# A change to a kernel

A Trainium2 kernel in Tile for eight cores. Each change is traced through the code before it is run; then its result is given, and at the end why.

## The inputs

From the reference program:

~~~python
kernel_name = 'mk_decoder_preln_d1_seqx_r4_9ad3fe'
~~~

The reference program's inputs, by name, type and shape, before any split over the cores:

~~~text
x: bfloat16 [16, 128, 256]
ctx_1024: bfloat16 [16, 128, 256]
L0_attn_latent_w: bfloat16 [256, 72]
L0_attn_latent_b: bfloat16 [72]
L0_attn_Wd_w: bfloat16 [16, 256, 72]
L0_attn_Wd_b: bfloat16 [16, 72]
L0_attn_out_w: bfloat16 [1152, 256]
L0_attn_out_b: bfloat16 [256]
L0_xattn_w: bfloat16 [1, 1, 256]
L0_xattn_u: bfloat16 [1, 1, 256]
L0_ffn_router_w: bfloat16 [8, 256]
L0_ffn_w_gate: bfloat16 [8, 512, 256]
L0_ffn_w_up: bfloat16 [8, 512, 256]
L0_ffn_w_down: bfloat16 [8, 256, 512]
~~~

## The kernel

This version passes the check below.

~~~python
from contextlib import ExitStack
import concourse.bass as bass
import concourse.tile as tile
from concourse import mybir
F32 = mybir.dt.float32
BF = mybir.dt.bfloat16
ACT = mybir.ActivationFunctionType
ALU = mybir.AluOpType
AX = mybir.AxisListType
RANKS = [list(range(8))]
CORES = ("core_a", "core_b", "hbm")
NEG = -1.0e30
SEG = 129
NS = 4 * SEG
def input_shard_spec():
    return {
        "x": (CORES, None, None),
        "ctx_1024": (CORES, None, None),
        "L0_ffn_w_gate": (CORES, None, None),
        "L0_ffn_w_up": (CORES, None, None),
        "L0_ffn_w_down": (CORES, None, None),
    }
def kernel(tc, ins, outs):
    nc = tc.nc
    V, S, G, T = nc.vector, nc.scalar, nc.gpsimd, nc.tensor
    out = outs[0]
    x, ctx = ins["x"], ins["ctx_1024"]
    es = ExitStack()
    cp = es.enter_context(tc.sbuf_pool(name="cp", bufs=1))
    wk = es.enter_context(tc.sbuf_pool(name="wk", bufs=2))
    pt = es.enter_context(tc.psum_pool(name="pt", bufs=1))
    pm = es.enter_context(tc.psum_pool(name="pm", bufs=3))
    def mmt(shape, nm, b, dt=F32):
        return pm.tile(shape, dt, name=nm, tag=f"mm{b}")
    def tpt(shape, nm, b, dt=BF):
        return pt.tile(shape, dt, name=nm, tag=f"tp{b}")
    xs = cp.tile([128, 2, 256], BF, name="xs")
    nc.sync.dma_start(out=xs[:], in_=x.rearrange("b t c -> t b c"))
    latw = cp.tile([128, 2, 72], BF, name="latw")
    nc.scalar.dma_start(out=latw[:], in_=ins["L0_attn_latent_w"].rearrange("(k p) l -> p k l", p=128))
    cs = cp.tile([128, 2, 256], BF, name="cs")
    nc.scalar.dma_start(out=cs[:], in_=ctx.rearrange("b t c -> t b c"))
    WL = 16 * 72 + 56
    wd = cp.tile([128, 2, WL], BF, name="wd")
    wu_c = cp.tile([128, 2, 2], BF, name="wu_c")
    latb_b = cp.tile([128, 72], BF, name="latb_b")
    latb_c = cp.tile([72, 1], BF, name="latb_c")
    wdb_c = cp.tile([128, 16], BF, name="wdb_c")
    V.memset(wdb_c[:], 0.0)
    outb_b = cp.tile([128, 256], BF, name="outb_b")
    rw_s = cp.tile([8, 256], BF, name="rw_s")
    wg_s = cp.tile([128, 2, 2, 256], BF, name="wg_s")
    wu_s = cp.tile([128, 2, 2, 256], BF, name="wu_s")
    wd_s = cp.tile([128, 2, 512], BF, name="wd_s")
    with nc.allow_non_contiguous_dma(reason="tiny"):
        nc.scalar.dma_start(out=latb_b[:], in_=ins["L0_attn_latent_b"].rearrange("(o l) -> o l", o=1).to_broadcast([128, 72]))
        nc.sync.dma_start(out=wu_c[:, 0], in_=ins["L0_xattn_w"].rearrange("a b (k p) -> p (a b k)", p=128))
        nc.sync.dma_start(out=wu_c[:, 1], in_=ins["L0_xattn_u"].rearrange("a b (k p) -> p (a b k)", p=128))
        nc.scalar.dma_start(out=outb_b[:], in_=ins["L0_attn_out_b"].rearrange("(o l) -> o l", o=1).to_broadcast([128, 256]))
        nc.sync.dma_start(out=latb_c[:], in_=ins["L0_attn_latent_b"].rearrange("(l o) -> l o", o=1))
        for hh in range(2):
            for k in range(2):
                nc.sync.dma_start(out=wd[:, k, hh * 576:(hh + 1) * 576].rearrange("p (h l) -> p h l", l=72),
                                  in_=ins["L0_attn_Wd_w"][hh * 8:(hh + 1) * 8, k * 128:(k + 1) * 128, :].rearrange("h p l -> p h l"))
            if hh == 0:
                nc.scalar.dma_start(out=wdb_c[0:72], in_=ins["L0_attn_Wd_b"].rearrange("h l -> l h"))
        nc.sync.dma_start(out=wg_s[:], in_=ins["L0_ffn_w_gate"].rearrange("e (b p j) h -> p (e b) j h", b=2, j=2))
        nc.sync.dma_start(out=wu_s[:], in_=ins["L0_ffn_w_up"].rearrange("e (b p j) h -> p (e b) j h", b=2, j=2))
        nc.sync.dma_start(out=wd_s[:], in_=ins["L0_ffn_w_down"].rearrange("e (hh p) f -> p (e hh) f", p=128))
        nc.sync.dma_start(out=rw_s[:], in_=ins["L0_ffn_router_w"][:, :])
    outw = cp.tile([128, 9, 256], BF, name="outw")
    nc.sync.dma_start(out=outw[:], in_=ins["L0_attn_out_w"].rearrange("(j p) c -> p j c", p=128))
    identf = cp.tile([128, 128], F32, name="identf")
    G.memset(identf[:], 0.0)
    G.affine_select(out=identf[:], in_=identf[:], compare_op=ALU.not_equal, fill=1.0, base=0,
                    pattern=[[-1, 128]], channel_multiplier=1)
    ident = cp.tile([128, 128], BF, name="ident")
    V.tensor_copy(ident[:], identf[:])
    zer = cp.tile([128, 512], BF, name="zer")
    V.memset(zer[:], 0.0)
    warm = mmt([128, 512], "warm", 0)
    for _ in range(12):
        T.matmul(warm[:], zer[:, 0:128], zer[:], start=True, stop=True)
    S.activation(zer[:, 0:1], warm[:, 0:1], ACT.Tanh)
    V.memset(wd[:, :, 1152:WL], 0.0)
    iota8 = cp.tile([128, 8], F32, name="iota8")
    for e in range(8):
        G.memset(iota8[:, e:e + 1], float(e))
    mhalf = cp.tile([128, 1], F32, name="mhalf")
    G.memset(mhalf[:], -0.5)
    kv = cp.tile([128, 2, 73], BF, name="kv")
    V.memset(kv[:, :, 72:73], 1.0)
    def ln_stats(src, nm, half=False):
        st = wk.tile([128, 6], F32, name="st_" + nm, tag="st_" + nm)
        V.bn_stats(st[:], src)
        mv = wk.tile([128, 2], F32, name="mv_" + nm, tag="mv_" + nm)
        V.bn_aggr(mv[:], st[:])
        rs = wk.tile([128, 1], F32, name="rs_" + nm, tag="rs_" + nm)
        ve = wk.tile([128, 1], F32, name="ve_" + nm, tag="ve_" + nm)
        if half:
            V.tensor_scalar(out=ve[:], in0=mv[:, 1:2], scalar1=4.0, scalar2=4e-5, op0=ALU.mult, op1=ALU.add)
        else:
            V.tensor_scalar(out=ve[:], in0=mv[:, 1:2], scalar1=1e-5, scalar2=None, op0=ALU.add)
        G.tensor_tensor(out=rs[:], in0=ve[:], in1=mhalf[:], op=ALU.pow)
        return mv, rs
    xn = cp.tile([128, 2, 256], BF, name="xn")
    xnT = cp.tile([128, 2, 256], BF, name="xnT")
    tp = tpt([128, 2, 2, 128], "tpx", 0)
    for b in range(2):
        mv, rs = ln_stats(xs[:, b], f"a{b}")
        V.tensor_scalar(out=xn[:, b], in0=xs[:, b], scalar1=mv[:, 0:1], scalar2=rs[:], op0=ALU.subtract, op1=ALU.mult)
        for k in range(2):
            T.transpose(tp[:, k, b], xn[:, b, k * 128:(k + 1) * 128], ident[:])
    V.tensor_copy(xnT[:].rearrange("p k t -> p (k t)"), tp[:].rearrange("p k b t -> p (k b t)"))
    kT = cp.tile([128, 256], BF, name="kT")
    G.memset(kT[:], 0.0)
    Q = cp.tile([128, 2, NS + 1], F32, name="Q")
    Ed = cp.tile([128, 2, NS + 1], F32, name="Ed")
    for tl in (Q, Ed):
        for k in range(2):
            V.memset(tl[:, k, 0:NS].rearrange("p (s t) -> p s t", t=SEG)[:, :, 0:1], 0.0)
            V.memset(tl[:, k, NS:NS + 1], 0.0)
    ewc = cp.tile([128, 4], F32, name="ewc")
    vT = cp.tile([128, 2, 2, 128], BF, name="vT")
    Fw = cp.tile([128, 2, NS + 1], F32, name="Fw")
    Bw = cp.tile([128, 2, NS + 1], F32, name="Bw")
    AB = cp.tile([128, 2, 2, 2, 128], F32, name="AB")
    qT = cp.tile([128, 16, 256], BF, name="qT")
    mine = cp.tile([128, 1536], F32, name="mine")
    allw = cp.tile([128, 3, 8, 512], F32, name="allw")
    m1f = cp.tile([128, 4, 128], BF, name="m1f")
    sel = cp.tile([128, 8, 128], BF, name="sel")
    xb = cp.tile([128, 2, 256], F32, name="xb")
    every = cp.tile([128, 2, 8, 256], BF, name="every")
    wkvT = cp.tile([128, 2, 2, 128], BF, name="wkvT")
    wkv = cp.tile([128, 2, 256], F32, name="wkv")
    x2 = cp.tile([128, 2, 256], F32, name="x2")
    hT = cp.tile([128, 2, 2, 128], BF, name="hT")
    rwT = cp.tile([128, 2, 8], BF, name="rwT")
    wp = cp.tile([128, 2, 8], F32, name="wp")
    both = [slice(b * 128, (b + 1) * 128) for b in range(2)]
    per = lambda s, n, d=BF: [cp.tile(s, d, name=f"{n}{b}") for b in range(2)]
    nmx = per([128, 16], "nmx")
    nmT = per([128, 2, 128], "nmT")
    for b in range(2):
        V.memset(nmT[b][:], 0.0)
    at = per([128, 16, 128], "at")
    z = per([128, 16, 72], "z")
    zT = per([128, 9, 128], "zT")
    x1 = per([128, 256], "x1", F32)
    gate = per([128, 256], "gate", F32)
    dummy = cp.tile([128, 1], BF, name="dummy")
    def latents():
        ps = mmt([128, 512], "ps_kT", 0)
        for k in range(2):
            T.matmul(ps[0:72, 0:256], latw[:, k], xnT[:, k], start=(k == 0), stop=(k == 1))
        S.activation(kT[0:72], ps[0:72, 0:256], ACT.Identity, bias=latb_c[:])
        ps = mmt([128, 2, 72], "ps_kv", 1)
        for b in range(2):
            for k in range(2):
                T.matmul(ps[:, b], xnT[:, k, both[b]], latw[:, k], start=(k == 0), stop=(k == 1))
        V.tensor_tensor(out=kv[:, :, 0:72], in0=ps[:], in1=latb_b[:].unsqueeze(1).to_broadcast([128, 2, 72]), op=ALU.add)
    def ctx_terms():
        S.activation(ewc[:], wu_c[:].rearrange("p a k -> p (a k)"), ACT.Exp)
        for k in range(2):
            G.tensor_copy(Ed[:, k, 0:NS].rearrange("p (s t) -> p s t", t=SEG)[:, :, 1:SEG],
                          ewc[:, k:k + 1].unsqueeze(2).to_broadcast([128, 4, 128]))
        S.copy(vT[:], tpc[:])
        for k in range(2):
            qv = Q[:, k, 0:NS].rearrange("p (a b t) -> p a b t", a=2, b=2)
            S.activation(qv[:, 1, :, 1:SEG], vT[:, k], ACT.Exp)
            G.tensor_tensor(out=qv[:, 0, :, 1:SEG], in0=qv[:, 1, :, 1:SEG], in1=vT[:, k], op=ALU.mult)
    def scan(k, back):
        sl = slice(NS, 0, -1) if back else slice(0, NS)
        V.tensor_tensor_scan(out=(Bw if back else Fw)[:, k, sl], data0=Ed[:, k, sl], data1=Q[:, k, sl],
                             initial=0.0, op0=ALU.mult, op1=ALU.add)
    def ctx_sums(k):
        fv, bv = [t[:, k, o:o + NS].rearrange("p (s t) -> p s t", t=SEG)[:, :, o:o + 128] for t, o in ((Fw, 0), (Bw, 1))]
        G.tensor_tensor(out=AB[:, k].rearrange("p a b t -> p (a b) t"), in0=fv, in1=bv, op=ALU.add)
    def ctx_now(k):
        abv = AB[:, k].rearrange("p a b t -> p (a b) t")
        V.scalar_tensor_tensor(out=abv, in0=Q[:, k, 0:NS].rearrange("p (s t) -> p s t", t=SEG)[:, :, 1:SEG],
                               scalar=ewc[:, 2 + k:3 + k], in1=abv, op0=ALU.mult, op1=ALU.add)
    def ctx_div(b, k):
        V.reciprocal(AB[:, k, 1, b], AB[:, k, 1, b])
        G.tensor_tensor(out=wkvT[:, k, b], in0=AB[:, k, 0, b], in1=AB[:, k, 1, b], op=ALU.mult)
    def ctx_back(b):
        tp = tpt([128, 2, 128], "tpk", b)
        for k in range(2):
            T.transpose(tp[:, k], wkvT[:, k, b], ident[:])
        S.mul(wkv[:, b], tp[:].rearrange("p k t -> p (k t)"), 0.5)
    def queries(hp):
        ps = mmt([128, 2, 256], "ps_q", hp % 2)
        for i in range(2):
            h = 2 * hp + i
            for k in range(2):
                T.matmul(ps[:, i], wd[:, k, h * 72:h * 72 + 128], xnT[:, k], start=(k == 0), stop=(k == 1))
        for i in range(2):
            S.activation(qT[:, 2 * hp + i], ps[:, i], ACT.Identity, bias=wdb_c[:, 2 * hp + i:2 * hp + i + 1])
    def flip(n, copy):
        ps = mmt([128, 4, 128], "ps_w", 1)
        if n < 2:
            sv = (wg_s, wu_s)[n][:].rearrange("p b j h -> p (b j h)").bitcast(F32).rearrange("p (q h) -> p q h", h=128)
            for q in range(4):
                T.transpose(ps[:, q], sv[:, q], identf[:])
        else:
            sv = wd_s[:].rearrange("p a f -> p (a f)").bitcast(F32).rearrange("p (a b q) -> p a b q", a=2, b=2)
            for b in range(2):
                for hh in range(2):
                    T.transpose(ps[:, b * 2 + hh], sv[:, hh, b], identf[:])
        copy(mine[:, n * 512:(n + 1) * 512], ps[:].rearrange("p q h -> p (q h)"))
        inc = cc.remote_dma_broadcast_einops(allw[:, n], mine[:, n * 512:(n + 1) * 512], remote_sem=cc.sems[n],
                                             repeat="R p f -> S p R f")
        cc.wait_inc(cc.sems[n], inc, acquire=[allw[:, n]])
    def router_weights():
        tp = tpt([128, 2, 8], "tpr", 1)
        for j in range(2):
            T.transpose(tp[:, j], rw_s[:].rearrange("e (p j) -> e j p", j=2)[:, j], ident[0:8, 0:8])
        S.copy(rwT[:], tp[:])
    def masks():
        G.affine_select(out=m1f[:], in_=zer[:].rearrange("p (a b) -> p a b", a=4), compare_op=ALU.is_ge, fill=NEG, base=0,
                        pattern=[[0, 4], [-1, 128]], channel_multiplier=1)
    def late_consts():
        G.tensor_copy(sel[:], ident[:, 0:8].unsqueeze(2).to_broadcast([128, 8, 128]))
        G.tensor_tensor(out=xb[:], in0=xs[:], in1=outb_b[:].unsqueeze(1).to_broadcast([128, 2, 256]), op=ALU.add)
    def rowmax(b, g):
        ps = mmt([128, 4, 128], "ps_s", b)
        T.matmul(ps[:], ident[:], m1f[:], start=True, stop=False)
        for i in range(4):
            T.matmul(ps[:, i], qT[:, 4 * g + i, both[b]], kT[:, both[b]], start=False, stop=(i == 3))
        V.tensor_reduce(out=nmx[b][:, 4 * g:4 * g + 4], in_=ps[:], axis=AX.X, op=ALU.max, negate=True)
    def maxT(b, hh):
        tpm = tpt([8, 128], "tpm", b)
        T.transpose(tpm[:], nmx[b][:, 8 * hh:8 * hh + 8], ident[:])
        V.tensor_copy(nmT[b][0:8, hh], tpm[:])
    def soft(b, g):
        ps = mmt([128, 4, 128], "ps_t", b)
        T.matmul(ps[:], kT[:, both[b]], qT[:, 4 * g:4 * g + 4, both[b]], start=True, stop=False)
        for i in range(4):
            T.matmul(ps[:, i], sel[:, (4 * g + i) % 8], nmT[b][:, g // 2], start=False, stop=(i == 3))
        a = at[b][:, 4 * g:4 * g + 4]
        S.activation(a, ps[:], ACT.Exp, scale=0.25)
        G.affine_select(out=a, in_=a, compare_op=ALU.is_ge, fill=0.0, base=0, pattern=[[0, 4], [1, 128]], channel_multiplier=-1)
    def values(b, g):
        ps = mmt([128, 4, 73], "ps_y", b)
        for i in range(4):
            T.matmul(ps[:, i], at[b][:, 4 * g + i], kv[:, b], start=True, stop=True)
        rc = wk.tile([128, 4], F32, name="rc", tag=f"rc{b}")
        V.reciprocal(rc[:], ps[:, :, 72])
        V.tensor_tensor(out=z[b][:, 4 * g:4 * g + 4], in0=ps[:, :, 0:72], in1=rc[:].unsqueeze(2).to_broadcast([128, 4, 72]), op=ALU.mult)
    def turn(b, j0, nj):
        tpz = tpt([128, 5, 128], "tpz", b)
        zf = z[b][:].rearrange("p h l -> p (h l)")
        for j in range(nj):
            T.transpose(tpz[:, j], zf[:, (j0 + j) * 128:(j0 + j + 1) * 128], ident[:])
        S.copy(zT[b][:, j0:j0 + nj], tpz[:, 0:nj])
    def project(b):
        ps = mmt([128, 512], "ps_o", b)
        for j in range(9):
            T.matmul(ps[:, 0:256], zT[b][:, j], outw[:, j], start=(j == 0), stop=(j == 8))
        V.tensor_tensor(out=x1[b][:], in0=ps[:, 0:256], in1=xb[:, b], op=ALU.add)
    mst = {}
    def mix_stats(b):
        mst[b] = ln_stats(x1[b][:], f"b{b}", half=True)
    def mix_gate(b):
        mv, rs = mst[b]
        sb = wk.tile([128, 1], F32, name="sb", tag=f"sb{b}")
        V.scalar_tensor_tensor(out=sb[:], in0=mv[:, 0:1], scalar=-1.0, in1=rs[:], op0=ALU.mult, op1=ALU.mult)
        S.activation(gate[b][:], x1[b][:], ACT.Tanh, scale=rs[:], bias=sb[:])
    def mix_add(b):
        V.scalar_tensor_tensor(out=gate[b][:], in0=gate[b][:], scalar=1.0, in1=wkv[:, b], op0=ALU.add, op1=ALU.mult)
        V.tensor_tensor(out=x2[:, b], in0=x1[b][:], in1=gate[b][:], op=ALU.add)
        mst[b] = ln_stats(x2[:, b], f"c{b}")
    def mix_norm(b):
        mv, rs = mst[b]
        hb = wk.tile([128, 256], BF, name="hb", tag=f"hb{b}")
        V.tensor_scalar(out=hb[:], in0=x2[:, b], scalar1=mv[:, 0:1], scalar2=rs[:], op0=ALU.subtract, op1=ALU.mult)
        tph = tpt([128, 2, 128], "tph", b)
        for j in range(2):
            T.transpose(tph[:, j], hb[:].rearrange("t (p j) -> t j p", j=2)[:, j], ident[:])
        V.tensor_copy(hT[:, b], tph[:])
    def route(b):
        sm = lambda n, s=(128, 8): wk.tile(list(s), F32, name=n, tag=f"{n}{b}")
        psl = mmt([128, 512], "ps_l", b)
        for j in range(2):
            T.matmul(psl[:, 0:8], hT[:, b, j], rwT[:, j], start=(j == 0), stop=(j == 1))
        lg = sm("lg")
        V.tensor_copy(lg[:], psl[:, 0:8])
        top = sm("top")
        V.max(top[:], lg[:])
        idx = wk.tile([128, 8], mybir.dt.uint32, name="idx", tag=f"idx{b}")
        V.max_index(idx[:], top[:], lg[:])
        idf = sm("idf", (128, 2))
        V.tensor_copy(idf[:], idx[:, 0:2])
        two = (128, 2, 8)
        lg2 = lg[:].unsqueeze(1).to_broadcast([128, 2, 8])
        top2 = top[:, 0:2].unsqueeze(2).to_broadcast([128, 2, 8])
        df, fa, oh = sm("df", two), sm("fa", two), sm("oh", two)
        V.tensor_tensor(out=df[:], in0=lg2, in1=top2, op=ALU.subtract)
        ab = sm("ab")
        V.scalar_tensor_tensor(out=ab[:], in0=lg[:], scalar=-1.0, in1=lg[:], op0=ALU.mult, op1=ALU.max)
        V.tensor_tensor(out=fa[:], in0=ab[:].unsqueeze(1).to_broadcast([128, 2, 8]), in1=top2, op=ALU.max)
        V.tensor_tensor(out=oh[:], in0=iota8[:].unsqueeze(1).to_broadcast([128, 2, 8]),
                        in1=idf[:].unsqueeze(2).to_broadcast([128, 2, 8]), op=ALU.is_equal)
        th, ed = sm("th", two), sm("ed", two)
        V.tensor_scalar(out=ed[:], in0=df[:], scalar1=0.0, scalar2=None, op0=ALU.min)
        S.activation(th[:], ed[:], ACT.Tanh, scale=0.5)
        V.tensor_scalar(out=ed[:], in0=th[:], scalar1=-1.0, scalar2=1.0, op0=ALU.mult, op1=ALU.add)
        V.reciprocal(ed[:], ed[:])
        V.scalar_tensor_tensor(out=ed[:], in0=th[:], scalar=1.0, in1=ed[:], op0=ALU.add, op1=ALU.mult)
        V.scalar_tensor_tensor(out=fa[:], in0=fa[:], scalar=0.02, in1=df[:], op0=ALU.mult, op1=ALU.add)
        V.scalar_tensor_tensor(out=fa[:, 1], in0=oh[:, 0], scalar=NEG, in1=fa[:, 1], op0=ALU.mult, op1=ALU.add)
        V.scalar_tensor_tensor(out=fa[:], in0=fa[:], scalar=0.0, in1=ed[:], op0=ALU.is_ge, op1=ALU.mult)
        den = sm("den", (128, 2))
        V.tensor_reduce(out=den[:], in_=fa[:], axis=AX.X, op=ALU.add)
        V.reciprocal(den[:], den[:])
        w = wp[:, b]
        V.tensor_scalar(out=w, in0=oh[:, 0], scalar1=den[:, 0:1], scalar2=None, op0=ALU.mult)
        V.scalar_tensor_tensor(out=w, in0=oh[:, 1], scalar=den[:, 1:2], in1=w, op0=ALU.mult, op1=ALU.add)
    def expert(b, d, ob):
        wgT, wuT = [allw[:, n, d].bitcast(BF).rearrange("p (b j f h) -> p b j f h", b=2, j=2, h=2) for n in range(2)]
        wdT = allw[:, 2, d].bitcast(BF).rearrange("p (b h j) -> p b h j", b=2, j=2)
        aT = wk.tile([128, 2, 2, 128], BF, name="aT", tag=f"aT{b}")
        for c in range(2):
            pg = mmt([128, 2, 2, 128], "ps_g", b)
            for i, w in enumerate((wgT, wuT)):
                for j in range(2):
                    for k in range(2):
                        T.matmul(pg[:, i, j], w[:, c, j, :, k], hT[:, b, k], start=(k == 0), stop=(k == 1))
            sg = wk.tile([128, 2, 128], BF, name="sg", tag=f"sg{b}")
            S.activation(sg[:], pg[:, 0], ACT.Silu)
            V.tensor_tensor(out=aT[:, c], in0=pg[:, 1], in1=sg[:], op=ALU.mult)
        py = tpt([128, 256], "ps_y2", b, F32)
        for c in range(2):
            for j in range(2):
                T.matmul(py[:], aT[:, c, j], wdT[:, c, :, j], start=(c + j == 0), stop=(c + j == 2))
        V.scalar_tensor_tensor(out=x2[:, b] if d < 7 else ob[:], in0=py[:], scalar=wp[:, b, d:d + 1], in1=x2[:, b], op0=ALU.mult, op1=ALU.add)
    def finish(b, ob):
        with tc.collective(replica_groups=RANKS, shared_outs=[every[:, b]], sems=1, stream=f"o{b}") as cc:
            inc = cc.remote_dma_broadcast_einops(every[:, b], ob[:], remote_sem=cc.sems[0], repeat="R p f -> S p R f")
            cc.wait_inc(cc.sems[0], inc, acquire=[every[:, b]])
        ov = out.rearrange("(r b) t c -> b t r c", b=2)[b]
        for i in range(2):
            (nc.sync if i % 2 else nc.scalar).dma_start(out=ov[:, 4 * i:4 * i + 4], in_=every[:, b, 4 * i:4 * i + 4])
    tpc = tpt([128, 2, 2, 128], "tpc", 1)
    for k in range(2):
        for b in range(2):
            T.transpose(tpc[:, k, b], cs[:, b, k * 128:(k + 1) * 128], ident[:])
    EN = mybir.EngineType
    with tc.collective(replica_groups=RANKS, shared_outs=[allw[:]], sems=3, stream="w") as cc, \
            tc.manual_schedule(engines={EN.PE, EN.DVE, EN.Activation, EN.Pool}):
        ctx_terms()
        masks()
        latents()
        for hp in range(4):
            queries(hp)
        scan(0, False)
        scan(1, False)
        late_consts()
        rowmax(0, 0)
        flip(0, S.copy)
        scan(0, True)
        queries(4)
        queries(5)
        ctx_sums(0)
        rowmax(0, 1)
        flip(1, V.tensor_copy)
        queries(6)
        queries(7)
        maxT(0, 0)
        rowmax(0, 2)
        soft(0, 0)
        rowmax(0, 3)
        soft(0, 1)
        scan(1, True)
        flip(2, S.copy)
        rowmax(1, 0)
        maxT(0, 1)
        values(0, 0)
        soft(0, 2)
        ctx_sums(1)
        soft(0, 3)
        values(0, 1)
        rowmax(1, 1)
        turn(0, 0, 4)
        rowmax(1, 2)
        values(0, 2)
        maxT(1, 0)
        rowmax(1, 3)
        values(0, 3)
        ctx_now(0)
        soft(1, 0)
        turn(0, 4, 5)
        ctx_now(1)
        maxT(1, 1)
        soft(1, 1)
        ctx_div(0, 0)
        project(0)
        mix_stats(0)
        ctx_div(0, 1)
        router_weights()
        soft(1, 2)
        values(1, 0)
        mix_gate(0)
        ctx_back(0)
        soft(1, 3)
        S.activation(dummy[:], at[1][:, 15, 0:1], ACT.Silu)
        values(1, 1)
        mix_add(0)
        turn(1, 0, 4)
        values(1, 2)
        ctx_div(1, 0)
        values(1, 3)
        mix_norm(0)
        turn(1, 4, 5)
        ctx_div(1, 1)
        project(1)
        mix_stats(1)
        ctx_back(1)
        mix_gate(1)
    mix_add(1)
    mix_norm(1)
    route(0)
    route(1)
    for b in range(2):
        ob = wk.tile([128, 256], BF, name="ob", tag=f"ob{b}")
        for d in range(8):
            expert(b, d, ob)
        finish(b, ob)
    es.close()
~~~

## The check

Each version is built for the chip and then run in the instruction-level simulator with its race detector on. The run must end, and the outputs must be finite and agree with the reference within bounds. A version can fail by a data race, a semaphore race, a deadlock, NaN or inf, wrong values, a read of memory that it has not written, or a refusal by the build. The simulator fills memory that was never written with NaN and refuses most reads of bytes that still belong to an earlier tile. Tile gives a tile its slot at its first write; tiles of one tag take their slots in the order in which the code first writes them, while other ready work may be reordered; a deadlock over slots is found when the kernel is built.

## Change 1, to the kernel above

~~~diff
--- before.py
+++ after.py
@@ -172,7 +172,7 @@
             G.tensor_tensor(out=qv[:, 0, :, 1:SEG], in0=qv[:, 1, :, 1:SEG], in1=vT[:, k], op=ALU.mult)
     def scan(k, back):
         sl = slice(NS, 0, -1) if back else slice(0, NS)
-        V.tensor_tensor_scan(out=(Bw if back else Fw)[:, k, sl], data0=Ed[:, k, sl], data1=Q[:, k, sl],
+        (G if back else V).tensor_tensor_scan(out=(Bw if back else Fw)[:, k, sl], data0=Ed[:, k, sl], data1=Q[:, k, sl],
                              initial=0.0, op0=ALU.mult, op1=ALU.add)
     def ctx_sums(k):
         fv, bv = [t[:, k, o:o + NS].rearrange("p (s t) -> p s t", t=SEG)[:, :, o:o + 128] for t, o in ((Fw, 0), (Bw, 1))]
~~~

### Trace

1. The diff has one hunk, in `scan(k, back)`. The engine of `tensor_tensor_scan` becomes `G` when `back` is true and stays `V` otherwise. It touches `Bw[:, k, sl]` (written) and `Ed[:, k, sl]`, `Q[:, k, sl]` (read), all SBUF, F32, `[128, 2, 517]`. No tag, PSUM bank, explicit semaphore or shape changes.

2. Indices. `SEG = 129`, so `NS = 516`. Forward calls `scan(0, False)` and `scan(1, False)` use 0..515 on `V`, as before. Backward calls `scan(0, True)` and `scan(1, True)` use `slice(516, 0, -1)`: 516, 515, ..., 1, which is 516 elements inside a row of 517. The middle trip is near 258, a zeroed segment head. No access leaves the tile, and both operands and the output walk in the same direction.

3. Are all bytes written before the first backward read? `V.memset(tl[:, k, NS:NS + 1], 0.0)` covers column 516 of `Q` and `Ed`. The other memset covers columns 0, 129, 258 and 387. `G.tensor_copy(Ed[...][:, :, 1:SEG]` fills the rest of `Ed`. `S.activation(qv[:, 1, :, 1:SEG]` and `G.tensor_tensor(out=qv[:, 0, :, 1:SEG]` fill the rest of `Q`. All are traced in setup or `ctx_terms()`, ahead of `scan`. No NaN fill is met here.

4. Does `ctx_sums` read only what the scan wrote? For `Bw` the offset is o = 1, so it views columns 1..516, taking 128 of each 129. The scan writes 1..516. The view closes within the written range.

5. Is there a race between two Pool instructions? The Trainium skill's GPSIMD page warns that consecutive Pool instructions are not a barrier between Q7 cores when a core reads partitions that another core wrote. Here every partition reads its own row: `Ed`, `Q`, `Bw` and `AB` all start at partition 0 and span 128, so core k stays on 16k..16k+15. Tile also tracks the read-after-write and supplies the semaphore. The reads by `G` of `Q` written by `S`, and of `Ed` zeroed by `V`, are cross-engine dependencies that Tile tracks too. The suspicion closes.

6. Can the manual order deadlock? On `G` the relevant order becomes `late_consts`, `scan(0, True)`, `ctx_sums(0)`, then the `affine_select` instructions of `soft(0, 0)` and `soft(0, 1)`, then `scan(1, True)`, then later selects and `ctx_sums(1)`. Each scan waits only on `ctx_terms` work written earlier. `ctx_sums(0)` also waits on `scan(0, False)` on `V`, which is earlier. `ctx_now(0)` on `V` waits on the earlier `ctx_sums(0)`. Every edge points backwards in the written order, so no cycle forms from this change. `values(0, 0)` may wait longer for `at`, which costs time only.

7. Would values change? The recurrence is the same F32 multiply then add from `initial=0.0`. If the instruction runs on Pool, nothing in the operands alters the result.

8. Is the instruction legal on Pool? The operands are all SBUF, so the rule against PSUM on GPSIMD is met. The opcode is the remaining question. In compute calls, the kernel gives Pool only `memset`, `affine_select`, `tensor_tensor` and `tensor_copy`. Every three-operand fused form is on `V`: `scalar_tensor_tensor` in `ctx_now`, `mix_gate`, `mix_add`, `route` and `expert`, although `ctx_now` sits between Pool's `ctx_sums` and Pool's multiply in `ctx_div` and has only SBUF operands. The Trainium skill's Vector engine page names `tensor_tensor_scan` with `scalar_tensor_tensor` among Vector instructions. The GPSIMD page's common operations list DMA, `memset`, `tensor_copy` and collectives, and the page measures `tensor_tensor`. The Trainium skill does not say whether a Pool scan exists. This does not close: a serial recurrence along the free dimension is a distinct opcode, and nothing printed shows Pool accepting it.

9. Weighing. Bounds, initial contents, ordering and values close in steps 2 to 7. The only open exposure is opcode legality in step 8, which the build would meet at the first `scan(0, True)`, before any simulated execution. The forecast leans to a refusal there, with a sizeable chance that Pool accepts the scan and the version passes. In that case the riskiest new access is the write of `Bw`, closed by Tile's edge to `in1=bv` in `ctx_sums`.

Verdict before the run: the build refuses it (chance of passing: 42 in 100).

### Result

The version was refused by the build.

~~~text
ValueError: I-327: Engine Pool is invalid for TensorScalarPtr instruction. Must be DVE. A tensor_tensor_scan runs only on the Vector engine (DVE), and the compiler refuses the program. Use nc.vector.tensor_tensor_scan
~~~

## Trying a fix

Step 8 found the fault: `scan(0, True)` puts `tensor_tensor_scan` on `G`, and the message rejects Pool for that `TensorScalarPtr` instruction, demanding DVE; `scan(1, True)` repeats it. The repair gives Pool the same backward recurrence through `tensor_copy` and `tensor_tensor`, by doubling.

~~~diff
--- before.py
+++ after.py
@@ -122,4 +122,5 @@
             V.memset(tl[:, k, NS:NS + 1], 0.0)
     ewc = cp.tile([128, 4], F32, name="ewc")
+    pw = cp.tile([128, 2, 7], F32, name="pw")
     vT = cp.tile([128, 2, 2, 128], BF, name="vT")
     Fw = cp.tile([128, 2, NS + 1], F32, name="Fw")
@@ -172,7 +173,21 @@
             G.tensor_tensor(out=qv[:, 0, :, 1:SEG], in0=qv[:, 1, :, 1:SEG], in1=vT[:, k], op=ALU.mult)
     def scan(k, back):
-        sl = slice(NS, 0, -1) if back else slice(0, NS)
-        (G if back else V).tensor_tensor_scan(out=(Bw if back else Fw)[:, k, sl], data0=Ed[:, k, sl], data1=Q[:, k, sl],
-                             initial=0.0, op0=ALU.mult, op1=ALU.add)
+        if not back:
+            V.tensor_tensor_scan(out=Fw[:, k, 0:NS], data0=Ed[:, k, 0:NS], data1=Q[:, k, 0:NS],
+                                 initial=0.0, op0=ALU.mult, op1=ALU.add)
+            return
+        G.tensor_copy(Bw[:, k, :], Q[:, k, :])
+        bs = Bw[:, k, 0:NS].rearrange("p (s t) -> p s t", t=SEG)
+        tmp = AB[:, k].rearrange("p a b t -> p (a b) t")
+        p = ewc[:, k:k + 1]
+        for j in range(7):
+            d = 1 << j
+            n = 128 - d
+            if j > 0:
+                G.tensor_tensor(out=pw[:, k, j:j + 1], in0=p, in1=p, op=ALU.mult)
+                p = pw[:, k, j:j + 1]
+            G.tensor_tensor(out=tmp[:, :, 0:n], in0=bs[:, :, 1 + d:SEG],
+                            in1=p.unsqueeze(2).to_broadcast([128, 4, n]), op=ALU.mult)
+            G.tensor_tensor(out=bs[:, :, 1:1 + n], in0=bs[:, :, 1:1 + n], in1=tmp[:, :, 0:n], op=ALU.add)
     def ctx_sums(k):
         fv, bv = [t[:, k, o:o + NS].rearrange("p (s t) -> p s t", t=SEG)[:, :, o:o + 128] for t, o in ((Fw, 0), (Bw, 1))]
~~~

Seven steps, distances 1 to 64, cover all 128 terms of a segment. The copied zeros at 129, 258, 387 and 516 stay untouched. `AB[:, k]` is free until `ctx_sums(k)`, and `pw` adds 56 bytes per partition. Each scan becomes 21 Pool instructions reading and writing matching partitions. Remaining risks are changed F32 rounding and the power reaching 64; both seem small because the original recurrence reaches greater distances. Chance of passing: 90 in 100.

The patched version passed the check.

The run confirms, in the simulator and not on a chip, that Pool can do the backward recurrence with `tensor_copy` and `tensor_tensor`, within the bounds. The patch cures the fault for the check and keeps that work on Pool. It gives up the single scan per backward call and the strict order of the F32 additions there, and it leaves one column of `pw` unused for each `k`.

## Why change 1 failed

The deciding rule comes from the build's message: a `tensor_tensor_scan` runs only on the Vector engine. The check is on engine and instruction kind; it names no operand, so SBUF placement and slice bounds could not satisfy it. In the passing kernel `V.tensor_tensor_scan` protected both directions. Pool may still compute the same recurrence, provided that it is written in instructions that Pool accepts.

On a chip. The build refuses this version, so no program exists and nothing reaches a chip.

The trace in hindsight. Step 8 decided it: it left the opcode's legality on Pool open, and the message settles that doubt as a ban.

Step 6 is false in "Each scan waits only on `ctx_terms` work". The backward scan also reads columns 129, 258, 387 and 516 of `Q` and `Ed`, which setup zeroes with `V.memset`, another engine once the scan sits on Pool. These writes are also earlier, so no cycle follows.

The race, value and deadlock arguments of steps 5 to 7 were never run for a Pool scan. The patched version passed with Pool work at the same two places in the order, but in other instructions, so it bears on them only indirectly. No second fault appeared.

To carry over. When a change moves an instruction to another engine, check that the engine accepts that instruction kind before tracing order or data; `tensor_tensor_scan` is accepted on the Vector engine only.
